# A change to a kernel

A Trainium2 kernel in Tile. Each change is traced through the code before it is run; then its result is given, and at the end why.

## The reference

~~~python
import numpy as np
import jax
import jax.numpy as jnp
def _softmax(x, axis=-1):
    return jax.nn.softmax(x, axis=axis)
def _gelu(x):
    return jax.nn.gelu(x, approximate=True)
def _silu(x):
    return jax.nn.silu(x)
def _sigmoid(x):
    return jax.nn.sigmoid(x)
def _layernorm(x, axis=-1, eps=1e-05):
    m = jnp.mean(x, axis=axis, keepdims=True)
    v = jnp.var(x, axis=axis, keepdims=True)
    return (x - m) / jnp.sqrt(v + eps)
def _scatter_add(tgt, idx, src, axis=0):
    return tgt.at[idx].add(src)
def _segment_sum(src, seg, n):
    return jax.ops.segment_sum(src, seg, n)
kernel_name = 'mk_gnn_preln_d1_gnn_r16_d8cdef'
def setup_inputs(seed: int=0):
    np.random.seed(seed)
    _w = jnp.asarray
    def _rec_inputs():
        import jax
        import jax.numpy as jnp
        _gk = jax.random.key(seed)
        x = -0.0002117 + 1 * jax.random.normal(jax.random.fold_in(_gk, 1), (625, 512), jnp.float32)
        _s = jax.random.randint(jax.random.fold_in(_gk, 2), (10000,), 0, 625, jnp.int32)
        _d = jax.random.randint(jax.random.fold_in(_gk, 3), (10000,), 0, 625, jnp.int32)
        _loop = jnp.arange(625, dtype=jnp.int32)
        src = jnp.concatenate([_s, _d, _loop])
        dst = jnp.concatenate([_d, _s, _loop])
        _o = jnp.argsort(dst, stable=True)
        src = src[_o]
        dst = dst[_o]
        edge_type_4 = jax.random.randint(jax.random.fold_in(_gk, 12), (20625,), 0, 4, jnp.int32)
        edge_weight = jax.random.uniform(jax.random.fold_in(_gk, 13), (20625,), jnp.float32, 0.0, 0.999995)
        return (x, src, dst, edge_type_4, edge_weight)
    x, src, dst, edge_type_4, edge_weight = _rec_inputs()
    def _L0_gnn_setup():
        import jax, jax.numpy as jnp
        import numpy as np
        DIM = 512
        NUM_REL = 4
        N_NODES = 3125
        N_EDGES = 10000
        def _layer_norm(x, g, b, eps=1e-05):
            mu = jnp.mean(x, axis=-1, keepdims=True)
            var = jnp.mean((x - mu) ** 2, axis=-1, keepdims=True)
            return (x - mu) * jax.lax.rsqrt(var + eps) * g + b
        key = jax.random.key(seed)
        ks = jax.random.split(key, 16)
        s = 1.0 / np.sqrt(DIM)
        inp = {'x': jax.random.normal(ks[0], (N_NODES, DIM), jnp.float32), 'edge_index': jax.random.randint(ks[1], (2, N_EDGES), 0, N_NODES, jnp.int32), 'edge_type': jax.random.randint(ks[2], (N_EDGES,), 0, NUM_REL, jnp.int32), 'edge_weight': jax.random.uniform(ks[3], (N_EDGES,), jnp.float32), 'W_self': jax.random.uniform(ks[4], (DIM, DIM), jnp.float32, -s, s), 'b_self': jnp.zeros((DIM,), jnp.float32), 'W_rel': jax.random.uniform(ks[5], (NUM_REL, DIM, DIM), jnp.float32, -s, s), 'b_rel': jnp.zeros((NUM_REL, DIM), jnp.float32), 'ln1_g': jnp.ones((DIM,), jnp.float32), 'ln1_b': jnp.zeros((DIM,), jnp.float32), 'ln2_g': jnp.ones((DIM,), jnp.float32), 'ln2_b': jnp.zeros((DIM,), jnp.float32), 'W_ffn1': jax.random.uniform(ks[6], (DIM, 2 * DIM), jnp.float32, -s, s), 'b_ffn1': jnp.zeros((2 * DIM,), jnp.float32), 'W_ffn2': jax.random.uniform(ks[7], (2 * DIM, DIM), jnp.float32, -1.0 / np.sqrt(2 * DIM), 1.0 / np.sqrt(2 * DIM)), 'b_ffn2': jnp.zeros((DIM,), jnp.float32)}
        return inp
    _L0_gnn_all = _L0_gnn_setup()
    _L0_gnn_in = {k: v for k, v in _L0_gnn_all.items() if k in ('W_self', 'b_self', 'W_rel', 'b_rel', 'ln1_g', 'ln1_b', 'ln2_g', 'ln2_b', 'W_ffn1', 'b_ffn1', 'W_ffn2', 'b_ffn2')}
    del _L0_gnn_all
    return {'x': x, 'src': src, 'dst': dst, 'edge_type_4': edge_type_4, 'edge_weight': edge_weight, 'L0_gnn_W_self': _L0_gnn_in['W_self'], 'L0_gnn_b_self': _L0_gnn_in['b_self'], 'L0_gnn_W_rel': _L0_gnn_in['W_rel'], 'L0_gnn_b_rel': _L0_gnn_in['b_rel'], 'L0_gnn_ln1_g': _L0_gnn_in['ln1_g'], 'L0_gnn_ln1_b': _L0_gnn_in['ln1_b'], 'L0_gnn_ln2_g': _L0_gnn_in['ln2_g'], 'L0_gnn_ln2_b': _L0_gnn_in['ln2_b'], 'L0_gnn_W_ffn1': _L0_gnn_in['W_ffn1'], 'L0_gnn_b_ffn1': _L0_gnn_in['b_ffn1'], 'L0_gnn_W_ffn2': _L0_gnn_in['W_ffn2'], 'L0_gnn_b_ffn2': _L0_gnn_in['b_ffn2']}
def reference(x, src, dst, edge_type_4, edge_weight, L0_gnn_W_self, L0_gnn_b_self, L0_gnn_W_rel, L0_gnn_b_rel, L0_gnn_ln1_g, L0_gnn_ln1_b, L0_gnn_ln2_g, L0_gnn_ln2_b, L0_gnn_W_ffn1, L0_gnn_b_ffn1, L0_gnn_W_ffn2, L0_gnn_b_ffn2):
    import jax
    import jax.numpy as jnp
    def _L0_gnn_ref(x, edge_index, edge_type, edge_weight, W_self, b_self, W_rel, b_rel, ln1_g, ln1_b, ln2_g, ln2_b, W_ffn1, b_ffn1, W_ffn2, b_ffn2):
        import jax, jax.numpy as jnp
        import numpy as np
        DIM = 512
        NUM_REL = 4
        N_NODES = 3125
        N_EDGES = 10000
        def _layer_norm(x, g, b, eps=1e-05):
            mu = jnp.mean(x, axis=-1, keepdims=True)
            var = jnp.mean((x - mu) ** 2, axis=-1, keepdims=True)
            return (x - mu) * jax.lax.rsqrt(var + eps) * g + b
        n = x.shape[0]
        src, dst = (edge_index[0], edge_index[1])
        xs = x[src]
        total_msg = jnp.zeros_like(xs)
        for r in range(NUM_REL):
            w_r = jnp.where(edge_type == r, edge_weight, 0.0)
            total_msg = total_msg + (xs @ W_rel[r] + b_rel[r]) * w_r[:, None]
        agg = jax.ops.segment_sum(total_msg, dst, num_segments=n)
        deg = jax.ops.segment_sum(edge_weight, dst, num_segments=n)
        agg = agg / jnp.maximum(deg, 1.0)[:, None]
        h = x @ W_self + b_self + agg
        x1 = _layer_norm(x + h, ln1_g, ln1_b)
        ffn = jax.nn.gelu(x1 @ W_ffn1 + b_ffn1, approximate=False) @ W_ffn2 + b_ffn2
        out = _layer_norm(x1 + ffn, ln2_g, ln2_b)
        return out
    edge_index = jnp.stack([src, dst])
    h = jnp.maximum(_layernorm(x, axis=-1), 0.0)
    x = x + _L0_gnn_ref(h, edge_index, edge_type_4, edge_weight, L0_gnn_W_self, L0_gnn_b_self, L0_gnn_W_rel, L0_gnn_b_rel, L0_gnn_ln1_g, L0_gnn_ln1_b, L0_gnn_ln2_g, L0_gnn_ln2_b, L0_gnn_W_ffn1, L0_gnn_b_ffn1, L0_gnn_W_ffn2, L0_gnn_b_ffn2)
    return x
_drawn_inputs = setup_inputs
def setup_inputs(seed=0):
    import zlib
    import numpy as np
    out = dict(_drawn_inputs(seed))
    spreads = {'L0_gnn_b_self': (0.0, 0.1),
     'L0_gnn_b_rel': (0.0, 0.1),
     'L0_gnn_ln1_g': (1.0, 0.2),
     'L0_gnn_ln1_b': (0.0, 0.1),
     'L0_gnn_ln2_g': (1.0, 0.2),
     'L0_gnn_ln2_b': (0.0, 0.1),
     'L0_gnn_b_ffn1': (0.0, 0.417),
     'L0_gnn_b_ffn2': (0.0, 0.1)}
    factors = {}
    for name, (base, spread) in spreads.items():
        noise = np.random.default_rng([zlib.crc32(name.encode()), seed]).standard_normal(out[name].shape)
        drawn = base * np.exp(spread * noise) if base else spread * noise
        out[name] = jnp.asarray(drawn.astype(out[name].dtype))
    for name, factor in factors.items():
        out[name] = (out[name] * factor).astype(out[name].dtype)
    return out
~~~

## The kernel

This version passes the check below. Parts that the changes do not touch are left out, as marked.

~~~python
from contextlib import ExitStack
import math
import concourse.bass as bass
import concourse.tile as tile
from concourse import mybir
from concourse.masks import make_identity
from concourse._compat import with_exitstack
F32 = mybir.dt.float32
F32R = mybir.dt.float32r
I32 = mybir.dt.int32
BF16 = mybir.dt.bfloat16
AF = mybir.ActivationFunctionType
ALU = mybir.AluOpType
P = 128
EG = 3
# ... lines 16 to 19 left out
class EdgePlan:
    def __init__(self, n_nodes, n_tiles, n_free, nb):
# ... lines 22 to 32 left out
        self.first = [b * P - (self.gap if b > 1 else 0) for b in range(nb)]
        self.rows = [(self.gap - 1 if b == 2 else 0, P - (b == 1)) for b in range(nb)]
        inner = [j for j in range(n_tiles) if set(self.blocks_of(j)) <= set(range(1, nb - 1))]
# ... lines 36 to 43 left out
        self.blocks = [self.blocks_of(j) for j in range(n_tiles)]
        self.window = [(self.row(lo), self.row(hi - 1) + 1) for lo, hi in self.window]
    def blocks_of(self, j):
        lo, hi = self.window[j]
        return list(range(self.row(lo) // P, self.row(hi - 1) // P + 1))
    def row(self, node):
        return node + (self.gap if node >= self.gap_at else 0)
# ... lines 51 to 56 stand in the diff
    BEHIND = 1.0
    LONGER = 1.04
    def __init__(self, buffers, tiles):
        self.buffers, self.tiles, self.ops, self.now = {**buffers, **{k: len(n) for k, n in tiles.items()}}, tiles, [], None
    def op(self, engine, us, fn, after=(), take=(), give=(), lag=0.08, rank=None, order=False, level=None):
        o = Plan.Op()
        o.engine, o.us, o.fn, o.take, o.give, o.lag, o.rank, o.level = engine, us, fn, list(take), list(give), lag, rank, level
        if engine == "PE":
            o.lag = max(lag, Plan.BEHIND)
            o.us = us * Plan.LONGER
        o.after = [(a, a.us if order and a.engine == engine else a.us + (0.0 if a.engine == engine == "PE" else a.lag))
                   for a in after if a is not None]
        o.n, o.at, o.nexts, o.buffers = len(self.ops), None, [], {}
        for a, _ in o.after:
            a.nexts.append(o)
        self.ops.append(o)
        return o
# ... lines 74 to 85 stand in the diff
        unused = {k: list(n) for k, n in self.tiles.items()}
        ranks = {o: o.rank if o.rank else (4, -o.tail) for o in left}
        key = lambda o: (*(ranks[o] if o.level is None else (o.level, *ranks[o][1:])), o.n)
        while left:
            for e in sorted((e for e in back if e[0] <= t + 1e-6), key=lambda e: e[0]):
                back.remove(e)
                buffers[e[1]] += 1
                if e[2] is not None:
                    unused[e[1]].append(e[2])
            can = {}
            for o in left:
                if free.get(o.engine, 0.0) > t + 1e-6 or any(buffers[k] < o.take.count(k) for k in o.take):
                    continue
                if any(a.at is None or a.at + d > t + 1e-6 for a, d in o.after):
                    continue
                if o.engine not in can or key(o) < key(can[o.engine]):
                    can[o.engine] = o
            for o in can.values():
                if any(buffers[k] < o.take.count(k) for k in o.take):
                    continue
                o.at = t
                for k in o.take:
                    buffers[k] -= 1
                    if k in unused:
                        o.buffers.setdefault(k, []).append(unused[k].pop(0))
                for k in o.give:
                    k, of, at = (k, None, 0) if isinstance(k, str) else (*k, 0)[:3]
                    back.append((t + o.us + o.lag, k, of.buffers[k][at] if isinstance(of, Plan.Op) else of))
                free[o.engine] = t + o.us
                left.remove(o)
                order.append(o)
            if not can:
                times = [e[0] for e in back] + list(free.values())
                times += [max(a.at + d for a, d in o.after) for o in left
                          if o.after and all(a.at is not None for a, _ in o.after)]
                t = min(x for x in times if x > t + 1e-6)
        return order
@with_exitstack
def gnn_layer(ctx, tc, x, edges, edge_line, edge_groups, w_self, w_rel, w_ffn1, w_ffn2, rows_in, bf_in, out, n_edges):
    nc = tc.nc
    N, D = out.shape
    R = w_rel.shape[0]
    F = w_ffn1.shape[2]
    NT = edges.shape[2]
    NB = -(-N // P)
    NP = NB * P
    KD = D // P
    KF = F // P
    EPS = 1e-5
    ep = EdgePlan(N, NT, n_edges - N, NB)
    plan = ep.blocks
    NC = R * NB
    HOTS = 8
    OUTER = (0, NB - 1)
# ... lines 140 to 143 left out
    PE, DVE, ACT = mybir.EngineType.PE, mybir.EngineType.DVE, mybir.EngineType.Activation
    const = ctx.enter_context(tc.tile_pool(name="const", bufs=1))
    work = ctx.enter_context(tc.tile_pool(name="work", bufs=2))
    dram = ctx.enter_context(tc.tile_pool(name="dram", bufs=1, space=bass.MemoryType.DRAM))
    ps = ctx.enter_context(tc.tile_pool(name="ps", bufs=1, space=bass.MemoryType.PSUM))
    ps_acc = ctx.enter_context(tc.tile_pool(name="ps_acc", bufs=1, space=bass.MemoryType.PSUM))
    ps_one = ctx.enter_context(tc.tile_pool(name="ps_one", bufs=1, space=bass.MemoryType.PSUM))
    ps_add = ctx.enter_context(tc.tile_pool(name="ps_add", bufs=1, space=bass.MemoryType.PSUM))
    mid = ctx.enter_context(tc.tile_pool(name="mid", bufs=1))
    own_buffers = {"ps": [ps.tile([P, D], F32, name=f"ps_{i}") for i in range(4)],
                   "add": [ps_add.tile([P, D], F32, name=f"add_{i}") for i in range(2)]}
    laid_out, given = [], {}
    def buffer(kind):
        n = given.get(kind, 0)
        if laid_out and laid_out[0].now is not None and kind in laid_out[0].now:
            n = next(laid_out[0].now[kind])
        else:
            given[kind] = (n + 1) % len(own_buffers[kind])
        return own_buffers[kind][n]
    early_stack = ctx.enter_context(ExitStack())
# ... lines 164 to 170 stand in the diff
    bf1 = bf[:, :KF]
    w1_sb = const.tile([P, KD, F], F32, name="w1_sb")
    w2_sb = const.tile([P, KF, D], F32, name="w2_sb")
    def load_x(b0, b1):
        nc.sync.dma_start(xs[:, b0:b1, :], x[ep.first[b0]:ep.first[b0] + (b1 - b0) * P, :].rearrange("(b p) d -> p b d", p=P))
# ... lines 176 to 179 left out
        for k0, k1 in ks:
# ... lines 181 to 183 left out
    zeros = const.tile([P, D], BF16, name="zeros")
# ... lines 185 to 187 left out
    for b, _, n in lines:
# ... lines 189 to 191 left out
        at = sum(n * P + 2 * NEAR + 1 for _, _, n in lines[:i])
# ... lines 193 to 198 left out
    def load_rows(to, n0, n1):
        nc.sync.dma_start(to, bass.AP(tensor=rows_in.tensor, offset=rows_in.offset + n0,
                                      ap=[[0, P], [1, n1 - n0]]))
# ... lines 202 to 210 left out
    load_rows(brel_bc[:, :D], 0, D)
    load_x(3, NB)
    clear_cells(0)
    nc.sync.dma_start(ed, edges)
# ... lines 215 to 221 stand in the diff
            clear_cells(1)
            nc.sync.dma_start(ws_sb, w_self)
            nc.sync.dma_start(bf, bf_in)
        if r == 1:
            load_wr(3)
# ... lines 227 to 234 stand in the diff
    nc.vector.memset(ones, 1.0)
    gelu_of = const.tile([P, 1], F32, name="gelu_of")
    GROUP0, GROUPS = ep.group0, ep.groups
    INNER = NB - len(OUTER)
# ... lines 239 to 253 left out
    before = early.tile([P, P], F32, name="before")
    all_ones = early.tile([P, P], F32, name="all_ones")
    half = const.tile([P, 1], F32, name="half")
    nc.vector.memset(half, -0.5)
    node_row = const.tile([P, NP], F32, name="node_row")
    nc.gpsimd.iota(node_row, pattern=[[1, NP]], base=0, channel_multiplier=0,
                   allow_small_or_imprecise_dtypes=True)
    def group_constants():
        nc.gpsimd.memset(all_ones, 1.0)
        nc.gpsimd.memset(xw, -1.0)
        nc.gpsimd.iota(xw[:, 4, 0:1], pattern=[[0, 1]], base=0, channel_multiplier=1,
                       allow_small_or_imprecise_dtypes=True)
    def aggregate(st, name, scaled=False):
        mv = work.tile([P, 2], F32, tag="mv", name=f"mv_{name}", bufs=HOTS)
        nc.vector.bn_aggr(mv, st)
        t = work.tile([P, 3], F32, tag="rs", name=f"rs_{name}", bufs=HOTS)
# ... lines 270 to 288 left out
    own_buffers["T"] = [const.tile([P, KD, P + 1], F32, name=f"T_{b}") for b in range(NB)]
# ... lines 290 to 321 left out
        at = [slice(*h) for h in zip(cuts, cuts[1:])]
# ... lines 323 to 345 left out
        halves = [h for h in range(rows_.start // (P // 2), rows_.stop // (P // 2))]
# ... lines 347 to 377 left out
        j0 = 0
# ... lines 379 to 400 left out
    NE = sum(n for _, _, n in banked_blocks)
    GW = D // NC
# ... lines 403 to 406 left out
        lo, hi = window(b, j)
# ... lines 408 to 412 left out
    key = mid.tile([P, 3, NE], F32, name="key")
# ... lines 414 to 423 left out
        for b, j0, n in banked_blocks:
# ... lines 425 to 434 left out
        for _, j0, n in banked_blocks:
# ... lines 436 to 494 left out
    def outer_sum(k, k0, box):
        b, n0, n1 = bank_of[k]
        lo, hi = window(*outer_tiles[k])
        if first_of_bank(k):
            bank[b, n0] = buffer("ps")
        for part in range(2):
            start = part == 0 and first_of_bank(k)
            end = n1 if start else hi
            nc.tensor.matmul(bank[b, n0][:, (lo - n0) * NC:(end - n0) * NC], box["ohw"][:, k - k0, part, :],
                             box[k][:, :(end - lo) * NC], start=start, stop=(last_of_bank(k) and part == 1))
    far = const.tile([P, 2 * len(lines)], F32, name="far")
    spill, place, found, weight, cell, line_f, line_key = [], [], [], [], [], [], []
    for b, _, n in lines:
        spill.append(early.tile([P, n], F32, name=f"spill_{b}"))
        nc.gpsimd.iota(spill[-1], pattern=[[1, n]], base=P * NC * P, channel_multiplier=n,
                       allow_small_or_imprecise_dtypes=True)
        for of, name in ((place, "place"), (found, "found"), (weight, "weight")):
            of.append((mid if name == "weight" else early).tile([P, n], F32, name=f"{name}_{b}"))
        cell.append(mid.tile([P, n], I32, name=f"cell_{b}"))
# ... lines 514 to 518 left out
        b, _, n = lines[i]
# ... lines 520 to 528 left out
        at = early.tile([P, n], F32, tag="line_t", name=f"line_t{b}", bufs=1)
# ... lines 530 to 543 left out
        b, _, n = lines[i]
        d = line_f[i][:, 1, :]
        junk = early.tile([P, 2, n], F32, tag="line_j", name=f"line_j{b}", bufs=1)
        for k, at in enumerate((2 * NEAR + 1, NEAR + 1)):
# ... lines 548 to 550 left out
        n, at, key = k1 - k0, slice(k0, k1), line_key[i]
# ... lines 552 to 577 left out
    def after_stores():
        wait_for(nc.gpsimd.memset(idle[:, :2], 0.0), stored[:NC - 1], "rows are stored")
    def load_sums(i):
# ... lines 581 to 584 left out
        if i:
            wait_for(load, made_row[-1:], "rows go first")
        wait_for(load,
                 scattered[i][:-1], "all cells are there")
    rdeg = const.tile([P, NB], F32, name="rdeg")
    W = ep.width
    starts = early.tile([P, -(-NT // 8), 8], F32, name="starts")
# ... lines 592 to 610 stand in the diff
                nc.vector.tensor_copy(rel[:, to], grouped(lim[:, 2, :])[:, :, 0])
                nc.vector.reduce_sum(whole[:, to], wgt_1, axis=mybir.AxisListType.X)
                nc.vector.tensor_add(whole[:, to], whole[:, to], grouped(wgt)[:, :, 0])
            else:
                nc.vector.tensor_copy(rel[:, to], lim[:, 2, of])
                nc.vector.tensor_copy(whole[:, to], wgt[:, of])
        nc.vector.tensor_copy(w3[:, :, 0], whole)
        nc.vector.tensor_sub(rest, whole, w3[:, :, 0])
        nc.vector.tensor_copy(w3[:, :, 1], rest)
# ... lines 620 to 626 stand in the diff
        first = grouped(dst_f)[:, :, 0:1].to_broadcast([P, GROUPS, EG - 1])
        middle = grouped(dst_f)[:, :, EG // 2:EG // 2 + 1].to_broadcast([P, GROUPS, EG])
        nc.vector.tensor_tensor(wgt_1, grouped(dst_f)[:, :, 1:], first, op=ALU.is_equal)
        nc.vector.tensor_mul(wgt_1, wgt_1, grouped(wgt)[:, :, 1:])
        nc.vector.scalar_tensor_tensor(wgt_g, grouped(dst_f), 0.0, middle, op0=ALU.add, op1=ALU.not_equal,
# ... lines 632 to 635 left out
        low = ep.rows[2][0]
        nc.vector.memset(behind, 0.0)
        nc.vector.tensor_scalar(behind[:, low - 1:low], before[:, low - 1:low], -1.0, 1.0, op0=ALU.mult, op1=ALU.add)
        for b, p, row in ((1, P - 1, ep.row(2 * P - 1)), (2, low - 1, 3 * P), (3, None, None)):
            to = xw[:, 0, b - 1:b]
            nc.vector.tensor_scalar(to, xw[:, 4, 0:1], float(b * P), None, op0=ALU.add)
            if row is not None:
# ... lines 643 to 655 stand in the diff
            for q in range(lo // D, (hi - 1) // D + 1):
                a, z_ = max(lo, q * D), min(hi, (q + 1) * D)
# ... lines 658 to 667 stand in the diff
        nc.tensor.matmul(first[:, :INNER], before, counts[:, 1:], start=True, stop=False)
        nc.tensor.matmul(first[:ep.rows[2][0], 1:2], behind, counts[:, 2:3], start=False, stop=False)
        for k in range(INNER):
            nc.tensor.matmul(first[:, k:INNER], all_ones, counts[:, :INNER - k], start=False, stop=(k == INNER - 1))
        nc.vector.tensor_scalar(x_group, first[:, :INNER], -1.0, 0.0, op0=ALU.add, op1=ALU.max)
# ... lines 673 to 677 left out
    def first_rows():
        wait_for(nc.vector.tensor_copy(x_cols, x_edges[:, :, :, 0:3]), made_row[-1:], "behind the last row")
# ... lines 680 to 700 left out
        nc.vector.scalar_tensor_tensor(ok, dst, float(P), ok, op0=ALU.is_lt, op1=ALU.mult, accum_out=x_found)
# ... lines 702 to 708 left out
        nc.vector.reduce_sum(x_deg, x_on, axis=mybir.AxisListType.X)
        nc.vector.tensor_add(rdeg[:, 1:NB - 1], rdeg[:, 1:NB - 1], x_deg)
        nc.vector.tensor_scalar(rdeg, rdeg, 1.0, None, op0=ALU.max)
# ... lines 712 to 728 left out
    def rsqrt_steps(box, first, on="DVE"):
# ... lines 730 to 750 left out
    def first_norm(zi, name, got, halves=False, root="DVE"):
# ... lines 752 to 764 left out
        rs = pow_step(got) if root == "POOL" else rsqrt_steps(got, "mean", root)
        return [("st", "DVE", 0.69, stats_, []), ("mean", "DVE", 0.38, mean_, ["st"])] + rs + [
            ("a", "DVE", 0.75, centred, ["mean"]), ("x1", "DVE", 0.97 if halves else 0.75, scaled, ["a", "r3"])]
    def root_steps(box, first):
        def root():
            nc.scalar.activation(box["t"][:, 1:2], box["t"][:, 0:1], AF.Sqrt)
        def improve():
            v, y, a = (box["t"][:, j:j + 1] for j in range(3))
            nc.vector.reciprocal(y, y)
# ... lines 774 to 792 stand in the diff
            cols = [slice(*c) for c in zip(cuts, cuts[1:])] if halves else [slice(0, D)]
            po, got = {}, {}
            def part(h, f0, f1):
                c = cols[h]
# ... lines 797 to 800 left out
                    nc.tensor.matmul(po[h][:n, :w], box["gT"][:, f, at], w2_sb[:, f, c],
                                     start=(f == 0), stop=(f == KF - 1))
# ... lines 803 to 833 left out
            norm += [] if halves else pow_step(got) if root == "POOL" else rsqrt_steps(got, "mean", root)
# ... lines 835 to 839 left out
        return [(lambda f=f: up(f), lambda f=f: act(f)) for f in range(KF)], [down(i) for i in range(len(members))]
    def store_block(b, o, c):
        (lo, hi), at = ep.rows[b], ep.first[b]
        whole = hi if hi - lo == P else lo + (hi - lo) // 16 * 16
# ... lines 844 to 850 stand in the diff
    OD1 = 3
    OH = 3
# ... lines 853 to 855 left out
    LAND, LATE = 3.6, ((8, 3.5), (56, 2.5), (120, 0.5))
    HOTS_AT, SELF_AT, ADDS_AT = (15, 16, 17), 15, (16, 17, 18)
    OHS = 3
    OW = 4
    GT = 2
    GATHER = 1.26
# ... lines 862 to 875 stand in the diff
        pieces += [(i, k, min(k + PIECE, n)) for k in range(0 if i else FIRST_PIECE, n, PIECE)]
    columns = []
    own_buffers.update(od1=[mid.tile([P, GW * NC], F32R, name=f"od1_{i}") for i in range(OD1)],
# ... lines 879 to 887 left out
        i, k0, k1 = pieces.pop(0)
        line_sums(i, k0, k1)
        columns.extend((i, k) for k in range(k0, k1))
    with tc.manual_schedule(engines={PE, DVE, ACT, mybir.EngineType.Pool}):
        nc.scalar.activation(gelu_of, ones, AF.Gelu)
        group_constants()
        warm = ps_one.tile([P, D], F32, tag="one", name="warm")
        for _ in range(WARM):
# ... lines 896 to 898 left out
        hots = []
# ... lines 900 to 903 left out
        for r in range(R):
            for i in range(NB):
# ... lines 906 to 919 left out
                while len(columns) > (BEHIND if not pieces and step <= FIRST_AT else 0):
                    scatter(*columns.pop(0))
                if step == LOAD_AT:
                    load_sums(0)
                if step == COLUMNS_OF_EDGES_AT:
                    outer_columns()
# ... lines 926 to 934 stand in the diff
                if step == SELF_AT:
                    for k in range(KD):
                        w_k = ws_sb[:, k, k * P:(k + 1) * P]
                        nc.vector.tensor_add(w_k, w_k, ident)
                if step in HOTS_AT:
# ... lines 940 to 955 left out
                if step == R * NB - 3:
                    total_outside = count_outside()
            later_loads(r)
        assert not columns
        assert not pieces and len(DEGREE_HOTS_AT) == len(chunks)
    early_stack.close()
    edge = ctx.enter_context(tc.tile_pool(name="edge", bufs=3))
    of_sum = {}
# ... lines 964 to 971 stand in the diff
    for kind, count in (("eh", EH), ("el", EL)):
        own_buffers[kind] = [edge.tile([P, D], F32R, name=f"{kind}_{i}", bufs=1) for i in range(count)]
    own_buffers["ow"] = [edge.tile([P, D], F32, name=f"ow_{i}", bufs=1) for i in range(OW)]
    own_buffers["gT"] = [edge.tile([P, KF, P], F32, name=f"gT_{i}", bufs=1) for i in range(GT)]
    own_buffers["oh"] = [edge.tile([P, G, P], F32R, name=f"oh_{i}", bufs=1) for i in range(OHS)]
    in_turn = {k: [(given.get(k, 0) + i) % len(n) if k == "ps" else i for i in range(len(n))] for k, n in own_buffers.items()}
    in_turn["T"] = []
    todo = Plan(dict(tr=0, acc=1, one=1), in_turn)
    laid_out.append(todo)
    op = todo.op
# ... lines 982 to 988 stand in the diff
    for n, b in enumerate((OUTER[0], OUTER[1], *inner)):
        first, second, added = self_part(b)
        rank = (2, 0.1 * n) if n < len(OUTER) else (5, n)
        s0 = op("PE", 1.735, first, take=["ps"], rank=rank)
        s = op("PE", 1.735, second, after=[s0], give=[("T", b)], lag=0.25, rank=rank)
        own[b] = op("DVE", 0.75, added, after=[s], give=[("ps", s0)], rank=(0.6,) if b in OUTER else None, level=4.5)
    acc = {}
# ... lines 996 to 1010 left out
        nc.vector.tensor_sub(box["low"], box["sum"], box["high"].bitcast(F32))
# ... lines 1012 to 1020 left out
        nc.vector.scalar_tensor_tensor(box["low"], ms[j], weight_of(j), box["high"].bitcast(F32),
                                       op0=ALU.mult, op1=ALU.subtract)
# ... lines 1023 to 1048 left out
            acc[bs] = ps_acc.tile([P, D], F32, tag="acc", name=f"acc{bs[0]}_{len(bs)}")
        w, of = ohs[0][:, q, :], of()
# ... lines 1051 to 1068 left out
        p = ps_one.tile([P, D], F32, tag="one", name="spin")
        for _ in range(n):
# ... lines 1071 to 1076 left out
    for bs in order_of:
        tiles = of_sum[bs]
# ... lines 1079 to 1084 left out
        passes, k0 = [], 0
# ... lines 1086 to 1096 left out
        for k, unit in enumerate(units):
# ... lines 1098 to 1114 left out
            for q, (j, g) in enumerate(zip(unit, got)):
# ... lines 1116 to 1122 left out
                elif q == 0:
                    h = row0 = op("ACT", 0.69, lambda j=j, box=box: first_row(j, ms, box), after=[g],
                                  take=["add"], give=[("ms", g)], lag=SLACK, rank=rank)
                else:
                    h = op("DVE", 0.75, lambda j=j, box=box, parts=parts: row_added(j, ms, box, parts), after=[g, h],
                           give=[("add", row0)] if whole and not parts else [("ms", g)], lag=LATER, rank=rank)
# ... lines 1129 to 1134 left out
            m = products(bs, passes, end, k - k0, ohs, box, unit[0], dict(high=high_op, low=h, hots=hots_op) if parts else dict(sum=h, hots=hots_op),
                         dict(high=[("eh", high_op)], low=[("el", h)] + back) if parts else dict(sum=[("ms", got[-1])] + back), rank)
            if bs == order_of[-1] and k + SPINS >= len(units):
                for _ in range(3 if end else 1):
                    op("PE", 0.55, lambda: spin(5), after=[m], take=["one"], give=["one"], rank=rank, level=9)
# ... lines 1140 to 1146 stand in the diff
        kept.update({(b, c + k): t[:, k, :] for k in range(n)})
        nc.sync.dma_start(t[:, :n, :], table[c * P:(c + n) * P, :].rearrange("(k p) d -> p k d", p=P))
    def chunk_sum(b, c, first, last):
        if first:
            acc[b,] = ps_one.tile([P, D], F32, tag="one", name=f"acc{b}")
        nc.tensor.matmul(acc[b,], sums_w[b][:, c, :], kept[(b, c) if (b, c) in kept else c], start=first, stop=last)
    landed = op("cells", CELLS, None)
    banked, before_ = [op("SP", 0.3, lambda: load_sums(1), after=[landed], lag=6.5, rank=(0, -1))], None
    for i, (k0, n_) in enumerate(later_groups):
        box = {}
        rank = (0.55, i)
# ... lines 1158 to 1162 left out
        else:
            h = hot_op = op("DVE", 0.1 + 0.15 * n_ + 0.40 * n_, lambda k0=k0, n_=n_, box=box: node_hots(k0, n_, box),
                   take=["os"] + ["od1"] * big + ["od"] * (n_ - big), rank=rank, level=0.1)
            h = w_op = op("ACT", 0.78 * n_, lambda k0=k0, n_=n_, box=box: weighted_hots(k0, n_, box), after=[h], take=["ohw"],
                          give=[("os", hot_op)], rank=(3, i))
        used = {"od": 0, "od1": 0}
        for k in range(k0, k0 + n_):
# ... lines 1170 to 1176 stand in the diff
            if last:
                steps = {}
                e = op("DVE", 0.38, lambda k=k, steps=steps: (steps.update(zip("ac", empty_bank(k))), steps["a"]()),
                       after=[before_, *banked[-1:]], rank=(0.5, i), level=0.25)
# ... lines 1181 to 1183 left out
    for i, (b, c) in enumerate([(OUTER[0], c) for c in (NC - 2, *held, *stay[:-2], NC - 1, *range(held[0]))]
                               + [(OUTER[1], c) for c in (*range(NL), *stay)]):
        if (b, c) not in here and c < NL and (b, c) not in kept:
# ... lines 1187 to 1189 left out
            here.update({(b, c + k): ld for k in range(n)})
        first, last = m[b] is None, i % NC == NC - 1
        m[b] = op("PE", 0.87, lambda b=b, c=c, first=first, last=last: chunk_sum(b, c, first, last),
# ... lines 1193 to 1205 stand in the diff
    def copy_turned(p, b, k0, k1):
        if k0 == 0:
            x1T[b] = buffer("T")
            if b == OUTER[0]:
# ... lines 1210 to 1212 left out
    for b in range(NB):
# ... lines 1214 to 1216 left out
        for name, eng, us, fn, needs in steps:
            made[name] = op(eng, us, fn, after=[made[a] for a in needs] if needs else dep + [own[b]],
                            lag=1.0 if name == "x1" and b != inner[-1] else 0.08, take=["ow"] if name == "a" else [],
                            give=[("ow", made["a"])] if name == "x1" else [],
                            rank=(0.4,) if b in OUTER else None)
        p = {}
        parts_ = ((0, KD // 2), (KD // 2, KD)) if b == inner[-1] else ((0, KD),)
        for k0, k1 in parts_:
            t = op("PE", 0.46 / len(parts_), lambda got=got, p=p, b=b, k0=k0, k1=k1: p.update(
# ... lines 1226 to 1232 stand in the diff
    row_last = h_last
    d_last = down_last = None
    turned_g2, root_of = [], const.tile([P, 1], F32, name="root_of")
    for blocks in together:
        members, n = [], 0
        last = blocks == together[-1]
        for b in blocks:
            nb_ = P
            members.append((slice(n, n + nb_), z[:, b, :], xs[:, b, :], lambda o, c, b=b: store_block(b, o, c)))
            n += nb_
        box = {}
# ... lines 1244 to 1253 stand in the diff
            up_0 = d_last if f == 0 else up_0
            gel.append(op("ACT", 0.66 if blocks == together[0] else 0.365, act, after=[d_last], give=[("ps", d_last)], rank=None))
        if last:
            turned_g2 = [op("DVE", 0.4, lambda: nc.vector.tensor_scalar(g2_bc, g2_bc, -RS / 2, None, op0=ALU.mult),
                            after=turned_g2),
                         op("ACT", 1.5, lambda: nc.scalar.activation(root_of, ones, AF.Sqrt), after=gel)]
        for i, (parts, norm) in enumerate(downs):
            made, d, po_op = {}, d_last, {}
            behind = down_last
            for h, f0, f1, us, fn in parts:
                d = op("PE", us, fn, after=gel[f0:f1] + [d, behind], take=["ps"] if f0 == 0 else [],
                       give=[("gT", up_0)] if f1 == KF and h == parts[-1][0] else [], rank=None)
# ... lines 1266 to 1288 left out
        dg = const.tile([P, NB], F32, name="dg_all")
# ... lines 1290 to 1307 left out
                pg = ps_one.tile([P, D], F32, tag="one", name=f"pg{b}")
# ... lines 1309 to 1312 left out
        nc.vector.tensor_scalar(dg, dg, 1.0, None, op0=ALU.max)
# ... lines 1314 to 1354 left out
_ROWS = ["L0_gnn_b_rel", "L0_gnn_b_self", "L0_gnn_ln1_g", "L0_gnn_ln1_b", "L0_gnn_ln2_g",
         "L0_gnn_ln2_b", "L0_gnn_b_ffn2"]
_OUTS = [((625, 512), "float32")]
def kernel(**inputs):
# ... lines 1359 to 1369 left out
        at = slice(ep.group0, ep.group0 + EG * ep.groups)
# ... lines 1371 to 1374 left out
    ep = EdgePlan(n_nodes, nt, n_edges - n_nodes, -(-n_nodes // P))
# ... lines 1376 to 1383 left out
    for _, j0, n in ep.lines():
# ... lines 1385 to 1393 left out
    rows = _np.concatenate([a[k].reshape(-1) for k in _ROWS])[None]
# ... lines 1395 to 1399 left out
    for name, v in [("x", x), ("edges", edges), ("edge_line", edge_line), ("edge_groups", edge_groups), *((k, a[k]) for k in _WS), ("rows", rows), ("bf", bf)]:
        arrays[f"in_{name}_dram"] = v
        args.append(nc.dram_tensor(f"in_{name}_dram", v.shape, mybir.dt.from_np(v.dtype), kind="ExternalInput").ap())
    for i, (shape, dtype) in enumerate(_OUTS):
        dt = mybir.dt.from_np(_np.dtype(dtype))
        args.append(nc.dram_tensor(f"out_{i}_dram", shape, dt, kind="ExternalOutput").ap())
# ... lines 1406 to 1409 left out
~~~

## The check

Each version is built for the chip and then run in the instruction-level simulator with its race detector on. The run must end, and the outputs must be finite and agree with the reference within bounds. A version can fail by a data race, a semaphore race, a deadlock, NaN or inf, wrong values, a read of memory that it has not written, or a refusal by the build. The simulator fills memory that was never written with NaN and refuses most reads of bytes that still belong to an earlier tile. Tile gives a tile its slot at its first write; tiles of one tag take their slots in the order in which the code first writes them, while other ready work may be reordered; a deadlock over slots is found when the kernel is built.

## Change 1, to the kernel above

~~~diff
--- before.py
+++ after.py
@@ -51,6 +51,7 @@
     def lines(self):
         outer = [(b, [j for j, bs in enumerate(self.blocks) if bs == [b]]) for b in (0, len(self.first) - 1)]
         return [(b, t[0], min(len(t), most)) for (b, t), most in zip(outer, LINES)]
+ORDER = []
 class Plan:
     class Op:
         pass
@@ -74,12 +75,24 @@
     def emit(self):
         for o in reversed(self.ops):
             o.tail = o.us + o.lag + max((b.tail for b in o.nexts), default=0.0)
-        order = self.times()
-        for o in order:
+        for o in self.written() if ORDER else self.times():
             if o.fn:
                 self.now = {k: iter(n) for k, n in o.buffers.items()}
                 o.fn()
         self.now = None
+    def written(self):
+        unused, done = {k: list(n) for k, n in self.tiles.items()}, set()
+        for n in ORDER:
+            o = self.ops[n]
+            assert all(a in done for a, _ in o.after)
+            for k in o.take:
+                if k in unused:
+                    o.buffers.setdefault(k, []).append(unused[k].pop(0))
+            for k, of, at in ((*g, 0)[:3] for g in o.give if not isinstance(g, str)):
+                unused[k].append(of.buffers[k][at] if isinstance(of, Plan.Op) else of)
+            done.add(o)
+        assert len(done) == len(self.ops) == len(ORDER)
+        return [self.ops[n] for n in ORDER]
     def times(self):
         left, order, t = list(self.ops), [], 0.0
         free, buffers, back = {"POOL": 3.9, "DVE": 1.2}, dict(self.buffers), []
@@ -164,7 +177,8 @@
     early = early_stack.enter_context(tc.tile_pool(name="early", bufs=1))
     xs = const.tile([P, NB, D], F32, name="xs")
     brel_bc = early.tile([P, R * D], F32, name="brel_bc")
-    rows = const.tile([P, 6 * D], F32, name="rows")
+    rows = const.tile([P, 5 * D], F32, name="rows")
+    bf2_bc = early.tile([P, D], F32, name="bf2_bc")
     ed = const.tile([P, 4, NT], I32, name="ed")
     ws_sb = const.tile([P, KD, D], F32, name="ws_sb")
     bf = const.tile([P, KF + KD], F32, name="bf")
@@ -215,7 +229,8 @@
     load_wr(1)
     load_line(1)
     load_rows(brel_bc[:, D:], D, R * D)
-    load_rows(rows, R * D, (R + 6) * D)
+    load_rows(rows, R * D, (R + 5) * D)
+    load_rows(bf2_bc, (R + 5) * D, (R + 6) * D)
     def later_loads(r):
         if r == 0:
             load_wr(2)
@@ -227,8 +242,8 @@
             nc.sync.dma_start(w1_sb, w_ffn1)
         if r == 2:
             nc.sync.dma_start(w2_sb, w_ffn2)
-    bself_bc, g1_bc, b1_bc, g2_bc, b2_bc, bf2_bc = (
-        rows[:, i * D:(i + 1) * D] for i in range(6))
+    bself_bc, g1_bc, b1_bc, g2_bc, b2_bc = (
+        rows[:, i * D:(i + 1) * D] for i in range(5))
     ident = const.tile([P, P], F32, name="ident")
     make_identity(nc, ident)
     ones = const.tile([P, 1], F32, name="ones")
@@ -592,19 +607,21 @@
     nc.gpsimd.iota(starts, pattern=[[ep.s8, -(-NT // 8)], [ep.s1, 8]], base=ep.base, channel_multiplier=0,
                    allow_small_or_imprecise_dtypes=True)
     dst_mod = const.tile([P, NT], F32, name="dst_mod")
-    deg_tiles = [*range(GROUP0), *range(GROUP0, GROUP0 + EG * GROUPS, EG), *range(GROUP0 + EG * GROUPS, NT)]
+    deg_tiles = [*range(GROUP0, GROUP0 + EG * GROUPS, EG), *range(GROUP0), *range(GROUP0 + EG * GROUPS, NT)]
     ND = len(deg_tiles)
-    deg_at = [(slice(0, GROUP0), slice(0, GROUP0)), (slice(GROUP0, GROUP0 + GROUPS), None),
-              (slice(GROUP0 + GROUPS, ND), slice(GROUP0 + EG * GROUPS, NT))]
+    deg_at = [(slice(0, GROUPS), None), (slice(GROUPS, GROUPS + GROUP0), slice(0, GROUP0)),
+              (slice(GROUPS + GROUP0, ND), slice(GROUP0 + EG * GROUPS, NT))]
+    rel = const.tile([P, ND], BF16, name="rel")
+    row_w = const.tile([P, W], BF16, name="row_w")
+    w3 = const.tile([P, ND, 4], BF16, name="w3")
+    outer_blocks = [0, 1, NB - 2, NB - 1]
+    outer_deg = const.tile([P, len(outer_blocks)], F32, name="outer_deg")
     def degree_columns():
         nc.vector.tensor_sub(lim[:, 2, :], dst_f, starts.rearrange("p a b -> p (a b)")[:, :NT])
         nc.vector.tensor_sub(lim[:, 2, :], lim[:, 2, :], shift[:, 1, :])
-        rel = early.tile([P, ND], BF16, name="rel")
-        row_w = const.tile([P, W], BF16, name="row_w")
         nc.vector.tensor_copy(row_w, node_row[:, :W])
-        w3 = early.tile([P, ND, 4], BF16, name="w3")
         nc.vector.memset(w3, 0.0)
-        nc.vector.memset(w3[:, deg_at[1][0], 3], 1.0)
+        nc.vector.memset(w3[:, deg_at[0][0], 3], 1.0)
         whole, rest = early.tile([P, ND], F32, name="deg_w"), lim[:, 3, :ND]
         for to, of in deg_at:
             if of is None:
@@ -620,7 +637,6 @@
         nc.vector.tensor_sub(w3[:, :, 2], rest, w3[:, :, 1])
         nc.vector.tensor_scalar(node_i[:, 1, :], node_i[:, 1, :], P - 1, None, op0=ALU.bitwise_and)
         nc.vector.tensor_copy(dst_mod, node_i[:, 1, :])
-        return rel, row_w, w3
     def grouped(t):
         return t[:, GROUP0:GROUP0 + EG * GROUPS].rearrange("p (k q) -> p k q", q=EG)
     def group_columns():
@@ -643,13 +659,12 @@
                 nc.vector.tensor_scalar(xw[:, 2, b - 1:b], to, float(b * P + p), float(row - b * P - p),
                                         op0=ALU.is_equal, op1=ALU.mult)
                 nc.vector.tensor_add(to, to, xw[:, 2, b - 1:b])
-    def degree_hots(j0, nj, rel, row_w, w3):
-        oc = early.tile([P, nj, W], BF16, tag="oc", name=f"oc_{j0}", bufs=3)
+    def degree_hots(j0, nj, oc):
         nc.vector.tensor_tensor(oc, rel[:, j0:j0 + nj].unsqueeze(2).to_broadcast([P, nj, W]),
                                 row_w.unsqueeze(1).to_broadcast([P, nj, W]), op=ALU.is_equal)
-        return j0, nj, oc, w3
+        return j0, nj, oc
     pdeg = {}
-    def degree_sums(j0, nj, oc, w3):
+    def degree_sums(j0, nj, oc):
         for j in range(j0, j0 + nj):
             s = ep.starts[deg_tiles[j]]
             lo, hi = max(s, 0), min(s + W, NP)
@@ -658,10 +673,40 @@
                 if q not in pdeg:
                     pdeg[q] = buffer("add")
                     nc.tensor.matmul(pdeg[q][:4, :], zeros[:, :4], zeros, start=True, stop=False)
-                last = j == ND - 1 or ep.starts[deg_tiles[j + 1]] >= (q + 1) * D
+                last = j == GROUPS - 1 or ep.starts[deg_tiles[j + 1]] >= (q + 1) * D
                 nc.tensor.matmul(pdeg[q][:4, a - q * D:z_ - q * D], w3[:, j, :], oc[:, j - j0, a - s:z_ - s],
                                  start=False, stop=last)
     dg = early.tile([4, NP], F32, name="dg")
+    box_dg = {}
+    def outer_degree_hots(j0, nj, oc):
+        oc.append(buffer("gT").rearrange("p f q -> p (f q)").bitcast(BF16)[:, :nj * W].rearrange("p (j w) -> p j w", w=W))
+        degree_hots(j0, nj, oc[0])
+    def outer_degree_sums(j0, nj, oc):
+        upper = ep.first[outer_blocks[2]] - 2 * P
+        for j in range(j0, j0 + nj):
+            s = ep.starts[deg_tiles[j]]
+            lo, hi = max(s, 0), min(s + W, N)
+            low = deg_tiles[j] < GROUP0
+            assert hi <= ep.first[2] if low else lo >= upper + 2 * P
+            at = lo if low else lo - upper
+            if j == GROUPS:
+                box_dg["p"] = buffer("ps")
+                nc.tensor.matmul(box_dg["p"][:4, :], zeros[:, :4], zeros, start=True, stop=False)
+            nc.tensor.matmul(box_dg["p"][:4, at:at + hi - lo], w3[:, j, :], oc[0][:, j - j0, lo - s:hi - s],
+                             start=False, stop=j == ND - 1)
+    def outer_degree_copy():
+        box_dg["s"] = buffer("ow")[:4, :]
+        nc.scalar.copy(box_dg["s"], box_dg["p"][:4, :])
+    def outer_degree_rows():
+        box_dg["r"] = buffer("ps")
+        for i in range(len(outer_blocks)):
+            nc.tensor.transpose(box_dg["r"][:, 4 * i:4 * i + 4], box_dg["s"][:, i * P:(i + 1) * P], ident[:4, :4])
+    def outer_degrees():
+        nc.vector.reduce_sum(outer_deg, box_dg["r"][:, :4 * len(outer_blocks)].rearrange("p (b k) -> p b k", k=4),
+                             axis=mybir.AxisListType.X)
+        for i in (0, 2):
+            b = outer_blocks[i]
+            nc.vector.tensor_add(rdeg[:, b:b + 2], rdeg[:, b:b + 2], outer_deg[:, i:i + 2])
     counts = const.tile([P, NB - 1], F32, name="counts")
     def first_edges():
         first = buffer("ps")
@@ -774,19 +819,19 @@
             nc.vector.scalar_tensor_tensor(a, y, v, y, op0=ALU.mult, op1=ALU.mult)
             nc.vector.scalar_tensor_tensor(y, a, 3.0, y, op0=ALU.subtract, op1=ALU.mult)
         return [("root", "ACT", 0.25, root, [first]), ("r3", "DVE", 0.55, improve, ["root", "a"])]
-    def feed_forward(x1T_b, box, members, name, halves=False, first=False, root="DVE"):
+    def feed_forward(x1T_b, box, members, name, halves=False, first=False, root="DVE", low=0):
         cuts = (0, 3 * D // 4, D)
         nn = members[-1][0].stop
         pus = {}
         def up(f):
             pu = pus[f] = buffer("ps")
             for k in range(KD):
-                nc.tensor.matmul(pu[:, :nn + first], w1_sb[:, k, f * P:(f + 1) * P], x1T_b()[:, k, :nn + first],
+                nc.tensor.matmul(pu[:, low:nn + first], w1_sb[:, k, f * P:(f + 1) * P], x1T_b()[:, k, low:nn + first],
                                  start=(k == 0), stop=(k == KD - 1))
         def act(f):
             if first:
                 nc.scalar.activation(bf1[:, f:f + 1], pus[f][:, nn:nn + 1], AF.Identity, bias=bf1[:, f:f + 1], scale=-1.0)
-            nc.scalar.activation(box["gT"][:, f, :nn], pus[f][:, :nn], AF.Gelu, bias=bf1[:, f:f + 1])
+            nc.scalar.activation(box["gT"][:, f, low:nn], pus[f][:, low:nn], AF.Gelu, bias=bf1[:, f:f + 1])
         def down(i):
             at, zi, xi, store = members[i]
             n = at.stop - at.start
@@ -844,7 +889,7 @@
         nc.sync.dma_start(out[at + lo:at + whole, c], o[lo:whole, c])
         if whole < hi:
             nc.scalar.dma_start(out[at + whole:at + hi, c], o[whole:hi, c])
-    DG = 26
+    DG = 15
     MS = 10
     SPINS = 4
     OD = 4
@@ -862,14 +907,16 @@
     SLACK = 1.2
     LATER = 0.3
     WHOLE = 3
-    POW, ROOTS = 0.9, (("ACT", "ACT", "ACT", "POOL", "ACT"), ("ACT",) * 5)
+    POW, ROOTS = 0.9, (("ACT", "ACT", "POOL", "ACT", "ACT"), ("ACT",) * 5)
     BEHIND = 5
     CELLS = 3.0
     FIRST_PIECE = 4
-    COLUMNS_AT, LINE_AT, DEGREE_HOTS_AT = (0, 2, 4, 7, 10, 12, 14), 9, (8, 9, 11, 12)
+    COLUMNS_AT, LINE_AT, DEGREE_HOTS_AT = (0, 2, 4, 7, 10, 12, 14), 9, (8, 9)
     COLUMNS_OF_EDGES_AT, LOAD_AT, LIMITS_AT = 5, 16, (3, 6)
     DEGREES_AT, SPREAD_AT, FIRST_AT = 13, 15, 16
-    chunks = [(j0, min(DG, ND - j0)) for j0 in range(0, ND, DG)]
+    chunks = [(j0, min(DG, GROUPS - j0)) for j0 in range(0, GROUPS, DG)]
+    ODG = -(-(ND - GROUPS) // GT)
+    outer_chunks = [(j0, min(ODG, ND - j0)) for j0 in range(GROUPS, ND, ODG)]
     later_groups = [(a, min(2, NE - a)) for a in range(0, NE, 2)]
     pieces = [(0, 0, FIRST_PIECE)]
     for i, (_, _, n) in enumerate(lines):
@@ -926,9 +973,10 @@
                     edge_columns()
                 if step == COLUMNS_OF_EDGES_AT + 1:
                     group_columns()
-                    cols = degree_columns()
+                    degree_columns()
                 if step in DEGREE_HOTS_AT:
-                    hots.append((step, degree_hots(*chunks[DEGREE_HOTS_AT.index(step)], *cols)))
+                    j0, nj = chunks[DEGREE_HOTS_AT.index(step)]
+                    hots.append((step, degree_hots(j0, nj, early.tile([P, nj, W], BF16, tag="oc", name=f"oc_{j0}", bufs=2))))
                 if step in ADDS_AT:
                     for b in range(*((0, 2), (2, 4), (4, NB))[ADDS_AT.index(step)]):
                         nc.vector.tensor_add(xs[:, b, :], xs[:, b, :], b2_bc)
@@ -964,8 +1012,10 @@
     for j in range(NT):
         if len(plan[j]) > 1 or plan[j][0] not in OUTER:
             of_sum.setdefault(tuple(plan[j]), []).append(j)
-    order_of = sorted(of_sum, key=lambda bs: (not set(bs) & set(OUTER), -bs[0] if set(bs) & set(OUTER) else bs))
     inner = [b for b in range(NB) if b not in OUTER]
+    inner = [*inner[:1], *inner[:0:-1]]
+    order_of = sorted(of_sum, key=lambda bs: (not set(bs) & set(OUTER), -bs[0] if set(bs) & set(OUTER) else
+                                              inner.index(bs[0]) if len(bs) == 1 else 0.5 + 0.1 * bs[0]))
     together = [[OUTER[0]], [OUTER[1]]] + [[b] for b in inner]
     G = 4
     own_buffers["ms"] = [edge.tile([P, D], F32, name=f"ms_{i}", bufs=1) for i in range(MS)]
@@ -982,7 +1032,19 @@
     at_ = {}
     rows_of_first = op("DVE", 2.2, first_rows, rank=(0.3,), level=0.2)
     first_ready = op("DVE", 2.7, first_found, after=[rows_of_first], rank=(0.3,), level=0.2)
-    first_ready = op("DVE", 1.05, first_degrees, after=[first_ready], rank=(0.3,), level=0.2)
+    degree_op, hots_ops = None, []
+    for j0, nj in outer_chunks:
+        oc = []
+        h = op("DVE", 1.6, lambda j0=j0, nj=nj, oc=oc: outer_degree_hots(j0, nj, oc), take=["gT"], rank=(0.3,), level=0.2)
+        first_sum = degree_op is None
+        degree_op = op("PE", 0.028 * nj + 0.1, lambda j0=j0, nj=nj, oc=oc: outer_degree_sums(j0, nj, oc),
+                       after=[h, degree_op], take=["ps"] if first_sum else [], give=[("gT", h)], lag=0.25, rank=(2, 0.05), level=0.3)
+        sum_op = degree_op if first_sum else sum_op
+    degree_op = op("ACT", 0.6, outer_degree_copy, after=[degree_op], take=["ow"], give=[("ps", sum_op)],
+                   rank=(2, 0.05))
+    spread_op = op("PE", 0.4, outer_degree_rows, after=[degree_op], take=["ps"], give=[("ow", degree_op)], lag=0.25, rank=(2, 0.05), level=0.3)
+    degree_op = op("DVE", 0.55, outer_degrees, after=[spread_op], give=[("ps", spread_op)], rank=(0.3,), level=0.2)
+    degrees_ready = op("DVE", 1.05, first_degrees, after=[first_ready, degree_op], rank=(0.3,), level=0.2)
     def read_outside():
         at_["outside"] = nc.values_load(n_out[0:1, 0:1], min_val=0, max_val=4 * P * NT)
     own = {}
@@ -1140,7 +1202,7 @@
         for q, b in enumerate(bs):
             half_ = slice(0, P) if len(bs) == 1 else slice(H, P) if q == 0 else slice(0, H)
             m = op("DVE", 0.75, lambda b=b, bs=bs, half_=half_: add_to(b, lambda: acc[bs], half_),
-                   after=[m, first_ready], give=["acc"] if b == bs[-1] else [], rank=(0.3, n), level=1.5 if len(bs) == 1 else 0.05)
+                   after=[m, degrees_ready], give=["acc"] if b == bs[-1] else [], rank=(0.3, n), level=1.5 if len(bs) == 1 else 0.05)
             adds[b].append(m)
     def chunk_load(b, c, n):
         t = const.tile([P, CH, D], F32, tag="tr", name=f"tr_{b}_{c}", bufs=LA)
@@ -1170,7 +1232,7 @@
             kind = "od1" if first_of_bank(k) else "od"
             used[kind] += 1
             first, last = first_of_bank(k), last_of_bank(k)
-            before_ = op("PE", 0.44, lambda k=k, k0=k0, box=box: outer_sum(k, k0, box),
+            before_ = op("PE", 0.21, lambda k=k, k0=k0, box=box: outer_sum(k, k0, box),
                          after=[h, before_], take=["ps"] if first else [],
                          give=[(kind, hot_op, used[kind] - 1)] + ([("ohw", w_op)] if k == k0 + n_ - 1 else []), lag=0.25, rank=(2, 1 + 0.01 * i), level=0.3)
             bank_op = before_ if first else bank_op
@@ -1193,13 +1255,13 @@
                   after=[m[b], here.get((b, c)), *(banked if b == OUTER[1] else [])], take=["one"] if first else [],
                   give=["tr"] if c < NL and (c + NL) % CH == CH - 1 else [], lag=0.25, rank=(2, 2 + 0.01 * i), level=1.5)
         if i == 8:
-            t = op("PE", 0.2, lambda: at_.update(copied=total_outside()), after=[m[b], first_ready], take=["ps"], lag=8.0, rank=(2, 2.085))
+            t = op("PE", 0.42, lambda: at_.update(copied=total_outside()), after=[m[b], first_ready], take=["ps"], lag=8.0, rank=(2, 2.085))
             t = op("DVE", 0.15, lambda: at_["copied"](), after=[t], give=[("ps", t)], lag=2.0, rank=(0.5,), level=4.5)
         if i == 2 * NC - 4:
             op("PE", 0.1, read_outside, after=[t, m[b]], rank=(2, 2.365))
     for b in OUTER:
         adds[b].append(op("DVE", 0.75, lambda b=b: add_to(b, lambda: acc[b,], slice(0, P)),
-                          after=[m[b], first_ready], give=["one"], rank=(0.4,)))
+                          after=[m[b], degrees_ready], give=["one"], rank=(0.4,)))
     turned, turned_in = {}, {}
     sums_done = {}
     x1T = {}
@@ -1226,7 +1288,7 @@
                 {k0: turn(got["x1"][:, k0 * P:k1 * P], f"x1_{b}_{k0}", k1 - k0)}),
                    after=[made["x1"]], take=["ps"], rank=(1,), level=0.05)
             turned[b] = op("ACT", 0.6 / len(parts_) + 0.05, lambda p=p, b=b, k0=k0, k1=k1: copy_turned(p, b, k0, k1),
-                           after=[t], take=[] if k0 else ["T"], give=[("ps", t)], rank=None)
+                           after=[t, turned.get(b)], take=[] if k0 else ["T"], give=[("ps", t)], rank=None)
             if k0 == 0:
                 turned_in[b] = turned[b]
         sums_done[b] = made["x1"]
@@ -1244,10 +1306,10 @@
         def new_gT(box=box, name=blocks[0]):
             box["gT"] = buffer("gT")
         ups, downs = feed_forward(lambda b=blocks[0]: x1T[b], box, members, blocks[0], halves=last, first=blocks == together[0],
-                                   root=ROOTS[1][blocks[0]])
+                                   root=ROOTS[1][blocks[0]], low=ep.rows[blocks[0]][0])
         gel = []
         for f, (up, act) in enumerate(ups):
-            d_last = op("PE", 1.66 if len(blocks) > 1 else 0.89,
+            d_last = op("PE", 0.89 * (P - ep.rows[blocks[0]][0]) / P,
                         (lambda up=up, new_gT=new_gT: (new_gT(), up())) if f == 0 else up,
                         after=[turned[b] for b in blocks] + [d_last], take=["ps"] + (["gT"] if f == 0 else []),
                         give=[("T", turned_in[blocks[0]])] if f == KF - 1 else [], rank=None, level=6)
~~~

### Trace

1. The hunks in order.
 - `ORDER = []`, `emit`, `written`: the choice of emission order.
 - `rows` shrinks from 6·D to 5·D, and `bf2_bc` becomes an `early` tile with its own load.
 - `deg_tiles` and `deg_at` put the groups first. `rel`, `row_w`, `w3` and the new `outer_deg` are const tiles.
 - `degree_hots` takes `oc` as an argument. `degree_sums` ends at `GROUPS - 1`.
 - New `outer_degree_*` functions use gT, ps and ow buffers and `rdeg`.
 - `feed_forward` gains `low`.
 - `DG`, `ROOTS`, `DEGREE_HOTS_AT` and the chunks change, and the `oc` tag goes to bufs=2.
 - `inner` and `order_of` are reordered.
 - New degree ops are added, and the adds wait for `degrees_ready`.
 - Costs change, and the second turned copy waits for the first.

2. `ORDER` is empty, so `self.written() if ORDER else self.times()` takes `times()` as before. `written` never runs. Closed.

3. Rows. `_ROWS` is b_rel (4·D), then five rows, then b_ffn2. `rows` takes R·D..(R+5)·D and `bf2_bc` takes (R+5)·D..(R+6)·D, so the names match their bytes. Does any use of `bf2_bc` come after `early_stack.close()`? No printed line reads it. The printed xs addition uses `b2_bc`, which stays const. The reading lines are left out.

4. Sizes. NT = ceil(20625/128) = 162 and ND = 162 − 2·GROUPS. Four chunks of 26 passed the old assertion, so ND is 79..104 and GROUPS is 29..41. The new assertion needs two chunks of 15, so GROUPS is 16..30. Both hold at 29 or 30. With about 33 edges a node, tiles inside blocks 1..3 number just over 90, which agrees with 30. The outer count is then 72, ODG = ceil(72/2) = 36, and the two chunks hold 36 each.

5. The gT view. KF·P = 1024 fp32 is 2048 bf16, so 36·W must be at most 2048, or W ≤ 56. W comes from left-out lines. A group of three tiles spans about 12 nodes. At six deviations of the edge counts (about 13 nodes a side) W is near 40, which fits. The slice is taken before the rearrange, so its shape is exact if W fits. bf16 operands in SBUF are legal for VectorE's compare and for the matmul.

6. Ownership of these buffers. The hots take gT and append the view to `oc`; the sum reads `oc[0]` and gives gT back through `("gT", h)`. The first sum takes ps. Its op is kept as `sum_op`, and the ScalarE copy returns ps with `("ps", sum_op)`. The copy takes ow; the transposes take another ps and return ow; the reduction returns that ps. Every release names the op that took the buffer. Operands read after `early` closes (`rel`, `row_w`, `w3`, `zeros`, `ident`) are const, and `oc`, `ow` are in `edge`. Closed.

7. PSUM bits. At `j == GROUPS` a matmul with `start=True` writes zeros over all 512 columns of four partitions; later ones use `start=False`. The Trainium skill's PSUM page says a first matmul clears the bank's bits and a later one accumulates where the bit is set, so this adds correctly. The copy reads `[:4, :]`, all of it written. Four transposes write columns 0..15 and the reduction reads exactly 16. Since w3's fourth column is 0 for outer tiles, summing four entries adds no count.

8. Column mapping. `ep.first` is [0, 128, 241, 369, 497] with gap 15. upper = 369 − 256 = 113. Low tiles keep node columns 0..255. High tiles map 369 to 256, 497 to 384 and 625 to 512. The last output slice ends at 512, within one bank. The assertions bound both sides: hi ≤ 241 and lo ≥ 369. Subtracting `shift[:, 1, :]` fits node coordinates, though its definition is left out. Block pairs (0,1) and (3,4) receive their own column pairs.

9. Does the inner degree path still cover what the spread reads? `pdeg[q]` is now opened only by groups. The last group starts near tile 121, about node 469, so its window ends near 495 and probably never reaches 512. `pdeg[1]` may then not exist. `outer_degrees` reads `rdeg` at columns 0 and 4, which earlier code has to write. If that code fills `dg` only from `pdeg` and transposes columns 497..624 for block 4, columns from 512 are unwritten; a fixed `pdeg[1]` would be a missing key. The copy and the spread are both in left-out lines, so no printed line settles this. It remains the main open risk.

10. The group part itself. Chunks 0..14 and 15..29 are emitted at steps 8 and 9, and `degree_sums` accepts `(j0, nj, oc)`. `last` tests `j == GROUPS - 1` before indexing j+1, so it does not run into the low outer tiles. Two `oc` tiles with bufs=2 need no slot reuse. w3's ones column follows `deg_at[0][0]`, which is now the groups. Closed.

11. Degree order. `first_degrees` adds `x_deg` and applies the maximum with 1, and it now waits for both `first_ready` and the outer reduction. Both add loops wait for `degrees_ready`. The outside count still needs only `first_ready`, as `x_found` comes before it.

12. Order of blocks. `[*inner[:1], *inner[:0:-1]]` gives [1, 3, 2]. Keys sort to (3,4), (0,1), (1), (1,2), (2,3), (3), (2), where present. Block 2 is last in both `together` and `inner[-1]`, so the split turn and the halves agree. `ROOTS[0]` moves POOL to index 2 with it. The second copy waits on `turned.get(b)`, so `turned[b]` covers both parts; the initial None is filtered by `op`.

13. `low`. Block 2 has rows (14, 128), so `up` computes columns 14..127, 114 wide, and `act` writes the same. `down` still reads columns 0..13 of gT. Are they unwritten? Blocks 0, 4, 1 and 3 each write all 128 columns, and the two gT buffers are returned in turn, so both hold finite earlier values in the same tile. Each column affects only its own output row, and `store_block` starts at lo = 14: whole = 14 + 112 = 126, then two rows on ScalarE's queue. No stale row reaches the output.

14. Space. Const loses 2 KiB and gains about 1 KiB for rel, w3 and `outer_deg`. Early gains the 2 KiB row, while its `oc` tiles shrink from 3·26·W to 2·15·W bf16. No visible growth is large.

15. Every printed buffer hand-off, range and release closes. The riskiest new access is the outer sum in a borrowed gT and PSUM bank, closed by `give=[("gT", h)]` and the zeroing matmul. What remains is step 9, an unwritten `dg` tail, which would appear as an unwritten read or NaN. As its reader is unseen, the forecast leans to a pass with real doubt.

Verdict before the run: it passes the check (chance of passing: 62 in 100).

### Result

The version produced NaN or inf.

~~~text
NonfiniteError: ps_3_81 has 339 nan elements, 17.65625%
~~~

## Trying a fix

Step 9 found this fault. `ps_3_81` shows 339 NaN of 1920 elements, likely 128 rows by five blocks by three weight columns; 339 is 3 times 113, block 4's rows from node 512 to 624. `dg` needs a defined tail where `pdeg[1]` is never opened.

~~~diff
--- before.py
+++ after.py
@@ -678,4 +678,5 @@
                                  start=False, stop=last)
     dg = early.tile([4, NP], F32, name="dg")
+    nc.vector.memset(dg, 0.0)
     box_dg = {}
     def outer_degree_hots(j0, nj, oc):
~~~

The memset gives every column of `dg` a zero before the copy out of `pdeg[0]` replaces columns 0 to 511. The transposes for block 4 then read zeros, and `outer_degrees` adds the outer edges' weights. Tile orders the memset and the copy, and no space is added. The left-out copy could still behave differently, and the NaN may have hidden wrong values in the new outer degree sums or block order, but the count of 113 rows fits closely. Chance of passing: 85 in 100.

The patched version passed the check.

The run confirms that an unwritten `dg` tail made the NaN; the patched version was not run on a chip. The patch cures the fault and keeps the change. That the copy "replaces columns 0 to 511" is a guess at left-out lines. It adds one VectorE write, which the copy must follow. Clearing only `dg[:, D:]` would likely do, as would opening `pdeg[1]` in `degree_sums`, at the cost of another `add` buffer.

## Why change 1 failed

Rule, from the check: memory never written holds NaN. What protected these lines before was the old loop over all degree tiles: its upper outer tiles opened `pdeg[1]`, whose `zeros` matmul wrote all 512 columns on four partitions. The tail is now no group's to fill, and zero is its right group share.

A chip would be harmed too (not run): it would take whatever bytes SBUF held as part of block 4's degrees, the divisor.

The trace in hindsight. Step 9 found the place: the last group's window ends "near 495", "`pdeg[1]` may then not exist", and "columns from 512 are unwritten". The false step was 15, which still named this risk but leaned to a pass because the reader was unseen. A pass needed some other writer for the tail of `dg`, and no printed line shows one.

Printed code spoke against that. `if q not in pdeg:` opens a bank only on demand, the loop now stops at the groups, and `outer_degrees` adds onto `rdeg[:, b:b + 2]` for b = 3, so column 4 of `rdeg` must already hold a value. No printed line of the failing version clears `dg` or that column. Step 9's alternative, a missing key, did not occur.

Step 8's offsets hold.

To carry over. When a loop that fills a buffer on demand is cut to fewer tiles, compute which columns the remaining windows reach and compare them with every column that later readers, such as an added accumulation, take to be written.
